# A change to a kernel

A Trainium2 kernel in Tile. Each change is traced through the code before it is run; then its result is given, and at the end why.

## The reference

~~~python
import numpy as np
import jax
import jax.numpy as jnp
def _softmax(x, axis=-1):
    return jax.nn.softmax(x, axis=axis)
def _gelu(x):
    return jax.nn.gelu(x, approximate=True)
def _silu(x):
    return jax.nn.silu(x)
def _sigmoid(x):
    return jax.nn.sigmoid(x)
def _layernorm(x, axis=-1, eps=1e-05):
    m = jnp.mean(x, axis=axis, keepdims=True)
    v = jnp.var(x, axis=axis, keepdims=True)
    return (x - m) / jnp.sqrt(v + eps)
def _scatter_add(tgt, idx, src, axis=0):
    return tgt.at[idx].add(src)
def _segment_sum(src, seg, n):
    return jax.ops.segment_sum(src, seg, n)
kernel_name = 'mk_seq_postln_d1_jaxref_r4_0c7530'
def setup_inputs(seed: int=0):
    np.random.seed(seed)
    _w = jnp.asarray
    def _L0_attn_setup():
        import jax, jax.numpy as jnp
        import numpy as np
        B, T, D = (1, 1024, 256)
        H, KD, VD = (16, 64, 64)
        MIN_THETA, MAX_THETA = (1.0, 10000.0)
        def _sin_cos(t, d, dtype):
            half = d // 2
            p = jnp.arange(half, dtype=dtype) / (half - 1)
            thetas = MIN_THETA * (MAX_THETA / MIN_THETA) ** p
            pos = jnp.arange(t, dtype=dtype)[:, None] / thetas[None, :]
            return (jnp.sin(pos), jnp.cos(pos))
        def _rope(x, sin, cos):
            d = x.shape[-1] // 2
            x_hi, x_lo = (x[..., :d], x[..., d:])
            y_lo = x_lo * cos + x_hi * sin
            y_hi = x_hi * cos - x_lo * sin
            return jnp.concatenate([y_lo, y_hi], axis=-1)
        key = jax.random.key(seed)
        k0, k1, k2 = jax.random.split(key, 3)
        x = jax.random.normal(k0, (B, T, D), dtype=jnp.float32)
        W_in = jax.random.normal(k1, ((2 * KD + VD) * H, D), dtype=jnp.float32) * 0.02
        b_in = jnp.zeros(((2 * KD + VD) * H,), dtype=jnp.float32)
        W_out = jax.random.normal(k2, (D, H * VD), dtype=jnp.float32) * 0.02
        b_out = jnp.zeros((D,), dtype=jnp.float32)
        return {'x': x, 'W_in': W_in, 'b_in': b_in, 'W_out': W_out, 'b_out': b_out}
    _L0_attn_in = _L0_attn_setup()
    def _L0_ffn_setup():
        import jax, jax.numpy as jnp
        import numpy as np
        N_EXPERTS = 16
        TOP_K = int(N_EXPERTS * 0.2)
        EPS = 1e-12
        key = jax.random.key(seed)
        ks = jax.random.split(key, 6)
        B, T, D, H, E = (4, 256, 256, 512, N_EXPERTS)
        x = jax.random.normal(ks[0], (B, T, D), dtype=jnp.float32)
        gate = jax.random.normal(ks[1], (D, E), dtype=jnp.float32)
        W1 = jax.random.normal(ks[2], (E, D, H), dtype=jnp.float32) * (1.0 / np.sqrt(D))
        b1 = jax.random.normal(ks[3], (E, H), dtype=jnp.float32) * 0.02
        W2 = jax.random.normal(ks[4], (E, H, D), dtype=jnp.float32) * (1.0 / np.sqrt(H))
        b2 = jax.random.normal(ks[5], (E, D), dtype=jnp.float32) * 0.02
        return {'x': x, 'gate': gate, 'W1': W1, 'b1': b1, 'W2': W2, 'b2': b2}
    _L0_ffn_in = _L0_ffn_setup()
    _d = {'L0_attn_x': _L0_attn_in['x'], 'L0_attn_W_in': _L0_attn_in['W_in'], 'L0_attn_b_in': _L0_attn_in['b_in'], 'L0_attn_W_out': _L0_attn_in['W_out'], 'L0_attn_b_out': _L0_attn_in['b_out'], 'L0_ffn_gate': _L0_ffn_in['gate'], 'L0_ffn_W1': _L0_ffn_in['W1'], 'L0_ffn_b1': _L0_ffn_in['b1'], 'L0_ffn_W2': _L0_ffn_in['W2'], 'L0_ffn_b2': _L0_ffn_in['b2']}
    _x0 = _d['L0_attn_x']
    _d['L0_attn_x'] = jax.random.normal(jax.random.fold_in(jax.random.key(seed), 1), (4, 1024, 256), dtype=_x0.dtype)
    del _x0
    return _d
def reference(L0_attn_x, L0_attn_W_in, L0_attn_b_in, L0_attn_W_out, L0_attn_b_out, L0_ffn_gate, L0_ffn_W1, L0_ffn_b1, L0_ffn_W2, L0_ffn_b2):
    def _L0_attn_ref(x, W_in, b_in, W_out, b_out):
        import jax, jax.numpy as jnp
        import numpy as np
        B, T, D = (1, 1024, 256)
        H, KD, VD = (16, 64, 64)
        MIN_THETA, MAX_THETA = (1.0, 10000.0)
        def _sin_cos(t, d, dtype):
            half = d // 2
            p = jnp.arange(half, dtype=dtype) / (half - 1)
            thetas = MIN_THETA * (MAX_THETA / MIN_THETA) ** p
            pos = jnp.arange(t, dtype=dtype)[:, None] / thetas[None, :]
            return (jnp.sin(pos), jnp.cos(pos))
        def _rope(x, sin, cos):
            d = x.shape[-1] // 2
            x_hi, x_lo = (x[..., :d], x[..., d:])
            y_lo = x_lo * cos + x_hi * sin
            y_hi = x_hi * cos - x_lo * sin
            return jnp.concatenate([y_lo, y_hi], axis=-1)
        b, t, _ = x.shape
        proj = x @ W_in.T + b_in
        i1, i2 = (KD * H, 2 * KD * H)
        q = proj[..., :i1].reshape(b, t, H, KD).transpose(0, 2, 1, 3)
        k = proj[..., i1:i2].reshape(b, t, H, KD).transpose(0, 2, 1, 3)
        v = proj[..., i2:].reshape(b, t, H, VD).transpose(0, 2, 1, 3)
        sin, cos = _sin_cos(t, KD, x.dtype)
        q = _rope(q, sin, cos)
        k = _rope(k, sin, cos)
        scale = 1.0 / np.sqrt(KD)
        att = jnp.einsum('bhqd,bhkd->bhqk', q, k) * jnp.asarray(scale, x.dtype)
        mask = jnp.tril(jnp.ones((t, t), dtype=bool))
        att = jnp.where(mask[None, None], att, jnp.asarray(-jnp.inf, x.dtype))
        att = jax.nn.softmax(att, axis=-1)
        y = jnp.einsum('bhqk,bhkd->bhqd', att, v)
        y = y.transpose(0, 2, 1, 3).reshape(b, t, H * VD)
        return y @ W_out.T + b_out
    def _L0_ffn_ref(x, gate, W1, b1, W2, b2):
        import jax, jax.numpy as jnp
        import numpy as np
        N_EXPERTS = 16
        TOP_K = int(N_EXPERTS * 0.2)
        EPS = 1e-12
        raw_gate = jax.nn.softmax(jnp.einsum('btd,de->bte', x, gate), axis=-1)
        _, topk_idx = jax.lax.top_k(raw_gate, TOP_K)
        mask = jax.nn.one_hot(topk_idx, raw_gate.shape[-1], dtype=raw_gate.dtype).sum(axis=2)
        gate_topk = mask * raw_gate
        gate_topk = gate_topk / jnp.maximum(jnp.sum(jnp.abs(gate_topk), axis=-1, keepdims=True), EPS)
        hidden = jax.nn.relu(jnp.einsum('btd,edh->bteh', x, W1) + b1)
        expert_out = jnp.einsum('bteh,ehd->bted', hidden, W2) + b2
        return jnp.einsum('bte,bted->btd', gate_topk, expert_out)
    x = L0_attn_x
    x = _layernorm(x + _L0_attn_ref(x, L0_attn_W_in, L0_attn_b_in, L0_attn_W_out, L0_attn_b_out), axis=-1)
    x = _layernorm(x + _L0_ffn_ref(x, L0_ffn_gate, L0_ffn_W1, L0_ffn_b1, L0_ffn_W2, L0_ffn_b2), axis=-1)
    return x
_drawn_inputs = setup_inputs
def setup_inputs(seed=0):
    import zlib
    import numpy as np
    out = dict(_drawn_inputs(seed))
    spreads = {'L0_attn_b_in': (0.0, 0.1), 'L0_attn_b_out': (0.0, 0.1)}
    factors = {'L0_ffn_b1': 5.124, 'L0_ffn_b2': 3.541}
    for name, (base, spread) in spreads.items():
        noise = np.random.default_rng([zlib.crc32(name.encode()), seed]).standard_normal(out[name].shape)
        drawn = base * np.exp(spread * noise) if base else spread * noise
        out[name] = jnp.asarray(drawn.astype(out[name].dtype))
    for name, factor in factors.items():
        out[name] = (out[name] * factor).astype(out[name].dtype)
    return out
~~~

## The kernel

This version passes the check below.

~~~python
from contextlib import ExitStack
import numpy as np
import concourse.bass as bass
import concourse.tile as tile
from concourse import mybir
from concourse._compat import with_exitstack
from concourse.bass import ds, ts
from concourse.masks import make_causal_mask, make_identity
FP = mybir.dt.float32
AF = mybir.ActivationFunctionType
ALU = mybir.AluOpType
AX = mybir.AxisListType
PSUM = bass.MemoryType.PSUM
P = 128
B, T, D = 4, 1024, 256
H, KD = 16, 64
NP = H // 2
HF = H * KD
DC = D // P
TC = T // P
NG = T // 512
NT = B * T
E, TOPK, FF = 16, 3, 512
FC = FF // P
NTC = NT // P
NTB = NT // 512
LN_EPS = 1e-5
GATE_EPS = 1e-12
NEG = -1e30
SCALE = 0.125
def layernorm(nc, pool, acc, c0, n, eps_t):
    stats = pool.tile([P, n, 6], FP, tag=f"ln_stats{n}")
    mv = pool.tile([P, n, 2], FP, tag=f"ln_mv{n}")
    for i in range(n):
        nc.vector.bn_stats(stats[:, i, :], acc[:, c0 + i, :])
    for i in range(n):
        nc.vector.bn_aggr(mv[:, i, :], stats[:, i, :])
    std = pool.tile([P, n], FP, tag=f"ln_std{n}")
    nc.scalar.activation(std, mv[:, :, 1], AF.Sqrt, bias=eps_t)
    rstd = pool.tile([P, n], FP, tag=f"ln_rstd{n}")
    nc.vector.reciprocal(rstd, std)
    for i in range(n):
        nc.vector.tensor_scalar(
            acc[:, c0 + i, :], acc[:, c0 + i, :], mv[:, i, 0:1], rstd[:, i : i + 1],
            ALU.subtract, ALU.mult,
        )
def attention(tc, acc, ident, eps_t, x, xT, w_inT, b_qk, b_v, w_outT, b_out, cos_t, sin_t):
    nc = tc.nc
    with ExitStack() as ctx:
        def pool(name, bufs, **kw):
            return ctx.enter_context(tc.tile_pool(name=name, bufs=bufs, **kw))
        cp = pool("a_const", 1)
        xp = pool("a_x", 2)
        vp = pool("a_v", 2)
        qkp = pool("a_qk", 2)
        pp = pool("a_p", 2)
        ptp = pool("a_pt", 3)
        yp = pool("a_y", 2)
        sp = pool("a_small", 4)
        ps_s = pool("ps_s", 2, space=PSUM)
        ps_t = pool("ps_t", 2, space=PSUM)
        ps_y = pool("ps_y", 1, space=PSUM)
        ps_p = pool("ps_p", 1, space=PSUM)
        xT_v = xT.rearrange("b (c p) t -> b p c t", p=P)
        w_v = w_inT.rearrange("(c p) f -> p c f", p=P)
        x_v = x.rearrange("b (c p) d -> p (b c) d", p=P)
        xts = {}
        def load_x(b):
            t = xp.tile([P, DC, T], FP, tag="xT")
            for c in range(DC):
                nc.sync.dma_start(out=t[:, c, :], in_=xT_v[b, :, c, :])
            xts[b] = t
            nc.sync.dma_start(out=acc[:, ts(b, TC), :], in_=x_v[:, ts(b, TC), :])
        wq, wk, wv = {}, {}, {}
        bqk = cp.tile([P, 2, NP], FP, tag="bqk")
        bq_s = cp.tile([P, NP], FP, tag="bq_s")
        cos = cp.tile([P, T], FP, tag="cos")
        sin = cp.tile([P, T], FP, tag="sin")
        bv = cp.tile([P, HF], FP, tag="bv")
        bo = cp.tile([P, D], FP, tag="bo")
        wo = cp.tile([P, NP, D], FP, tag="wo")
        mask = cp.tile([P, P], FP, tag="mask")
        def load_w(p):
            for n, (d, off) in enumerate(((wq, 0), (wk, HF))):
                d[p] = cp.tile([P, DC, P], FP, tag=f"w{n}_{p}", name=f"w{n}_{p}")
                nc.sync.dma_start(out=d[p], in_=w_v[:, :, ds(off + p * P, P)])
            if p % 2 == 0:
                wv[p // 2] = cp.tile([P, DC, 2 * P], FP, tag=f"wv_{p}", name=f"wv_{p}")
                nc.sync.dma_start(out=wv[p // 2], in_=w_v[:, :, ds(2 * HF + p * P, 2 * P)])
        nc.scalar.dma_start(out=bqk, in_=b_qk)
        load_w(0)
        load_x(0)
        nc.scalar.dma_start(out=cos, in_=cos_t)
        nc.scalar.dma_start(out=sin, in_=sin_t)
        nc.scalar.dma_start(out=bv, in_=b_v.partition_broadcast(P))
        nc.scalar.dma_start(out=bo, in_=b_out.partition_broadcast(P))
        make_causal_mask(nc, mask, NEG)
        nc.vector.tensor_scalar_mul(bq_s, bqk[:, 0, :], SCALE)
        for p in range(1, NP):
            load_w(p)
        nc.scalar.dma_start(out=wo, in_=w_outT.rearrange("(c p) d -> p c d", p=P))
        rot = {}
        vs = {}
        def residual(b):
            nc.gpsimd.tensor_tensor(
                acc[:, ts(b, TC), :], acc[:, ts(b, TC), :],
                bo.unsqueeze(1).to_broadcast([P, TC, D]), ALU.add,
            )
        def proj(n):
            b, p = divmod(n, NP)
            xt = xts[b]
            out = []
            for i, w in enumerate((wq[p], wk[p])):
                raw = qkp.tile([P, T], FP, tag="raw")
                for g in range(NG):
                    ps = ps_p.tile([P, 512], FP, tag="pp")
                    for c in range(DC):
                        nc.tensor.matmul(
                            ps, lhsT=w[:, c, :], rhs=xt[:, c, ts(g, 512)],
                            start=(c == 0), stop=(c == DC - 1),
                        )
                    nc.scalar.activation(
                        raw[:, ts(g, 512)], ps, AF.Identity,
                        bias=(bq_s if i == 0 else bqk[:, 1, :])[:, p : p + 1],
                        scale=SCALE if i == 0 else 1.0,
                    )
                swp = qkp.tile([P, T], FP, tag="swp")
                for r in range(4):
                    nc.sync.dma_start(out=swp[ts(r, 32), :], in_=raw[ts(r ^ 1, 32), :])
                nc.gpsimd.tensor_tensor(swp, swp, cos, ALU.mult)
                res = qkp.tile([P, T], FP, tag=f"rot{i}")
                nc.vector.tensor_tensor(res, raw, sin, ALU.mult)
                nc.gpsimd.tensor_tensor(res, res, swp, ALU.add)
                out.append(res)
            rot[n] = out
            if p % 2 == 0:
                v = vp.tile([P, TC, 2 * P], FP, tag="v")
                for cc in range(TC // 2):
                    ps = ps_p.tile([P, 2, 2 * P], FP, tag="pp")
                    for u in range(2):
                        for c in range(DC):
                            nc.tensor.matmul(
                                ps[:, u, :], lhsT=xt[:, c, ts(2 * cc + u, P)], rhs=wv[p // 2][:, c, :],
                                start=(c == 0), stop=(c == DC - 1),
                            )
                    nc.vector.tensor_tensor(
                        v[:, ts(cc, 2), :], ps,
                        bv[:, ds(p * P, 2 * P)].unsqueeze(1).to_broadcast([P, 2, 2 * P]), ALU.add,
                    )
                vs[b, p // 2] = v
        probs = {}
        def scores(n, g, i):
            q, k = rot[n]
            qc = 4 * g + i
            w = (qc + 1) * P
            tiles = []
            for hh in range(2):
                rows = ts(hh, KD)
                s = ps_s.tile([P, T], FP, tag="s")
                tiles.append(s)
                for k0 in range(0, w, 512):
                    n_k = min(512, w - k0)
                    nc.tensor.matmul(
                        s[:, ds(k0, n_k)], lhsT=q[rows, ts(qc, P)], rhs=k[rows, ds(k0, n_k)],
                        start=True, stop=True,
                    )
            for hh in range(2):
                s = tiles[hh]
                nc.vector.tensor_tensor(s[:, ts(qc, P)], s[:, ts(qc, P)], mask, ALU.add)
                nmax = sp.tile([P, 1], FP, tag="nmax")
                nc.vector.tensor_reduce(nmax, s[:, :w], AX.X, ALU.max, negate=True)
                pr = pp.tile([P, w], FP, tag=f"p{qc}", name=f"p{qc}")
                rsum = sp.tile([P, 1], FP, tag="rsum")
                nc.scalar.activation(pr, s[:, :w], AF.Exp, bias=nmax, accum_out=rsum)
                rinv = sp.tile([P, 1], FP, tag="rinv")
                nc.vector.reciprocal(rinv, rsum)
                nc.gpsimd.tensor_scalar(pr, pr, rinv, 1.0, ALU.mult, ALU.mult)
                probs[n, g, hh, i] = pr
        evac = [0]
        def av_steps(n, g):
            b, p = divmod(n, NP)
            st = {}
            def trans(hh, j):
                def go():
                    i0 = max(0, j - 4 * g)
                    tp = ps_t.tile([P, 512], FP, tag="t")
                    for i in range(i0, 4):
                        nc.tensor.transpose(tp[:, ts(i, P)], probs[n, g, hh, i][:, ts(j, P)], ident)
                    pt = ptp.tile([P, 512], FP, tag="pt")
                    if evac[0] % 2:
                        nc.vector.tensor_copy(pt[:, i0 * P :], tp[:, i0 * P :])
                    else:
                        nc.scalar.copy(pt[:, i0 * P :], tp[:, i0 * P :])
                    evac[0] += 1
                    st[hh, j] = pt
                return go
            def mul(hh, j):
                def go():
                    if "y" not in st:
                        st["y"] = ps_y.tile([P, 512], FP, tag="y", name="y_ps")
                    q0 = max(0, j - 4 * g) * P
                    nc.tensor.matmul(
                        st["y"][ts(hh, KD), q0:],
                        lhsT=vs[b, p // 2][:, j, ds((p % 2) * P + hh * KD, KD)],
                        rhs=st.pop((hh, j))[:, q0:],
                        start=(j == 0), stop=(j == 4 * g + 3),
                    )
                return go
            def close():
                yT = yp.tile([P, 512], FP, tag="yT")
                nc.scalar.copy(yT, st["y"])
                st["yT"] = yT
            def out(u):
                def go():
                    ps = ps_p.tile([P, 2, D], FP, tag="pp")
                    for v in range(2):
                        nc.tensor.matmul(
                            ps[:, v, :], lhsT=st["yT"][:, ts(2 * u + v, P)], rhs=wo[:, p, :],
                            start=True, stop=True,
                        )
                    a = acc[:, ds(b * TC + 4 * g + 2 * u, 2), :]
                    nc.vector.tensor_tensor(a, ps, a, ALU.add)
                return go
            order = [(hh, j) for hh in range(2) for j in range(4 * g + 4)]
            steps = [trans(*order[0])]
            for prev, nxt in zip(order, order[1:]):
                def both(prev=prev, nxt=nxt):
                    trans(*nxt)()
                    mul(*prev)()
                steps.append(both)
            steps.append(lambda: (mul(*order[-1])(), close()))
            return steps, [out(0), out(1)]
        n_pairs = B * NP
        proj(0)
        residual(0)
        load_x(1)
        last, outs = None, []
        for n in range(n_pairs + 1):
            if n < n_pairs:
                b, p = divmod(n, NP)
                if n + 1 < n_pairs:
                    proj(n + 1)
                if p == NP - 2 and b + 1 < B:
                    residual(b + 1)
                if p == NP - 1 and b + 2 < B:
                    load_x(b + 2)
            for g in range(NG):
                steps = last or ([], [])
                todo = steps[0]
                done_at = [len(todo) * (i + 1) // 4 for i in range(4)]
                at = 0
                for i in range(4):
                    if n < n_pairs:
                        scores(n, g, i)
                    while at < done_at[i]:
                        todo[at]()
                        at += 1
                    if outs and i < 2:
                        outs.pop(0)()
                for o in outs:
                    o()
                outs = list(steps[1])
                last = av_steps(n, g) if n < n_pairs else None
                if n >= n_pairs:
                    for o in outs:
                        o()
                    outs = []
                    break
                if g == 1 and p == 0 and b > 0:
                    layernorm(nc, sp, acc, (b - 1) * TC, TC, eps_t)
        layernorm(nc, sp, acc, (B - 1) * TC, TC, eps_t)
def moe(tc, load_expert, acc, ident, eps_t, gate_sb, b1_sb, b2_sb, rank, out):
    nc = tc.nc
    with ExitStack() as ctx:
        def pool(name, bufs, **kw):
            return ctx.enter_context(tc.tile_pool(name=name, bufs=bufs, **kw))
        cp = pool("m_const", 1)
        hp = pool("m_h", 3)
        sp = pool("m_small", 2)
        ps_h = pool("ps_h", 4, space=PSUM)
        ps_o = pool("ps_o", 3, space=PSUM)
        ps_r = pool("ps_r", 1, space=PSUM)
        xTs = []
        logits = ps_r.tile([P, NTC, E], FP, tag="logits")
        for tb in range(NTB):
            t = cp.tile([P, DC, 512], FP, tag=f"x2T{tb}", name=f"x2T{tb}")
            for c in range(DC):
                ps = ps_h.tile([P, 512], FP, tag="h")
                for u in range(4):
                    nc.tensor.transpose(ps[:, ts(u, P)], acc[:, tb * 4 + u, ts(c, P)], ident)
                if c % 2:
                    nc.vector.tensor_copy(t[:, c, :], ps)
                else:
                    nc.scalar.copy(t[:, c, :], ps)
            xTs.append(t)
            for u in range(4):
                for c in range(DC):
                    nc.tensor.matmul(
                        logits[:, tb * 4 + u, :], lhsT=t[:, c, ts(u, P)], rhs=gate_sb[:, c, :],
                        start=(c == 0), stop=(c == DC - 1),
                    )
        full = [P, NTC, E]
        def bc(t):
            return t.unsqueeze(2).to_broadcast(full)
        lg = cp.tile(full, FP, tag="lg")
        m = cp.tile([P, NTC], FP, tag="m")
        nc.vector.tensor_reduce(m, logits, AX.X, ALU.max)
        nc.vector.tensor_tensor(lg, logits, bc(m), ALU.subtract)
        pr = cp.tile(full, FP, tag="pr")
        nc.scalar.activation(pr, lg, AF.Exp)
        s = cp.tile([P, NTC], FP, tag="s")
        nc.vector.tensor_reduce(s, pr, AX.X, ALU.add)
        nc.vector.reciprocal(s, s)
        nc.vector.tensor_tensor(pr, pr, bc(s), ALU.mult)
        gates = cp.tile(full, FP, tag="gates")
        hot = cp.tile(full, FP, tag="hot")
        rank_b = rank.unsqueeze(1).to_broadcast(full)
        for r in range(TOPK):
            nc.vector.tensor_reduce(m, lg, AX.X, ALU.max)
            nc.vector.tensor_tensor(hot, lg, bc(m), ALU.is_equal)
            nc.vector.tensor_tensor(hot, hot, rank_b, ALU.mult)
            nc.vector.tensor_reduce(m, hot, AX.X, ALU.max)
            nc.vector.tensor_tensor(hot, rank_b, bc(m), ALU.is_equal)
            if r == 0:
                nc.vector.tensor_copy(gates, hot)
            else:
                nc.vector.tensor_tensor(gates, gates, hot, ALU.add)
            if r < TOPK - 1:
                nc.vector.scalar_tensor_tensor(lg, hot, -3e38, lg, ALU.mult, ALU.add)
        nc.vector.tensor_tensor(gates, gates, pr, ALU.mult)
        nc.vector.tensor_reduce(s, gates, AX.X, ALU.add)
        nc.vector.tensor_scalar_max(s, s, GATE_EPS)
        nc.vector.reciprocal(s, s)
        nc.vector.tensor_tensor(gates, gates, bc(s), ALU.mult)
        def add_b2(tb):
            gp = ps_h.tile([P, 512], FP, tag="h")
            for u in range(4):
                nc.tensor.transpose(gp[:E, ts(u, P)], gates[:, tb * 4 + u, :], ident)
            gT = sp.tile([E, 512], FP, tag="gT")
            nc.scalar.copy(gT, gp[:E, :])
            for u in range(2):
                ps = ps_o.tile([P, 2, D], FP, tag="o")
                for v in range(2):
                    nc.tensor.matmul(
                        ps[:, v, :], lhsT=gT[:, ts(2 * u + v, P)], rhs=b2_sb, start=True, stop=True
                    )
                a = acc[:, ds(tb * 4 + 2 * u, 2), :]
                nc.vector.tensor_tensor(a, ps, a, ALU.add)
        def hidden(e, w1, tb):
            h = hp.tile([P, FC, 512], FP, tag="h")
            for f in range(FC):
                ps = ps_h.tile([P, 512], FP, tag="h")
                for c in range(DC):
                    nc.tensor.matmul(
                        ps, lhsT=w1[:, c, ts(f, P)], rhs=xTs[tb][:, c, :],
                        start=(c == 0), stop=(c == DC - 1),
                    )
                nc.scalar.activation(h[:, f, :], ps, AF.Relu, bias=b1_sb[:, e, f : f + 1])
            return h
        def combine(e, w2, tb, h):
            for u in range(2):
                ps = ps_o.tile([P, 2, D], FP, tag="o")
                for v in range(2):
                    for f in range(FC):
                        nc.tensor.matmul(
                            ps[:, v, :], lhsT=h[:, f, ts(2 * u + v, P)], rhs=w2[:, f, :],
                            start=(f == 0), stop=(f == FC - 1),
                        )
                for v in range(2):
                    c = tb * 4 + 2 * u + v
                    nc.vector.scalar_tensor_tensor(
                        acc[:, c, :], ps[:, v, :], gates[:, c, e : e + 1], acc[:, c, :],
                        ALU.mult, ALU.add,
                    )
        out_v = out.rearrange("b (c p) d -> p (b c) d", p=P)
        def finish(tb):
            layernorm(nc, sp, acc, tb * 4, 4, eps_t)
            nc.sync.dma_start(out=out_v[:, ts(tb, 4), :], in_=acc[:, ts(tb, 4), :])
        prev = None
        for e in range(E):
            w1, w2 = load_expert(e)
            for tb in range(NTB):
                h = hidden(e, w1, tb)
                if prev is not None:
                    combine(*prev)
                    if prev[0] == E - 1:
                        finish(prev[2])
                if e == 0:
                    add_b2(tb)
                prev = (e, w2, tb, h)
        combine(*prev)
        finish(prev[2])
@with_exitstack
def block_kernel(
    ctx, tc, x, xT, w_inT, b_qk, b_v, w_outT, b_out, cos_t, sin_t, gate, w1, b1, w2, b2, rank_t, out
):
    nc = tc.nc
    cp = ctx.enter_context(tc.tile_pool(name="const", bufs=1))
    wpool = ctx.enter_context(tc.tile_pool(name="experts", bufs=2))
    ident = cp.tile([P, P], FP, tag="ident")
    make_identity(nc, ident)
    eps_t = cp.tile([P, 1], FP, tag="eps")
    nc.vector.memset(eps_t, LN_EPS)
    acc = cp.tile([P, NTC, D], FP, tag="acc")
    w1_v = w1.rearrange("e (c p) f -> e p c f", p=P)
    w2_v = w2.rearrange("e (c p) d -> e p c d", p=P)
    def load_expert(e):
        a = wpool.tile([P, DC, FF], FP, tag="w1", name="w1")
        b = wpool.tile([P, FC, D], FP, tag="w2", name="w2")
        nc.sync.dma_start(out=a, in_=w1_v[e])
        nc.sync.dma_start(out=b, in_=w2_v[e])
        return a, b
    attention(tc, acc, ident, eps_t, x, xT, w_inT, b_qk, b_v, w_outT, b_out, cos_t, sin_t)
    gate_sb = cp.tile([P, DC, E], FP, tag="gate")
    nc.scalar.dma_start(out=gate_sb, in_=gate.rearrange("(c p) e -> p c e", p=P))
    b1_sb = cp.tile([P, E, FC], FP, tag="b1")
    nc.scalar.dma_start(out=b1_sb, in_=b1)
    b2_sb = cp.tile([E, D], FP, tag="b2")
    nc.scalar.dma_start(out=b2_sb, in_=b2)
    rank = cp.tile([P, E], FP, tag="rank")
    nc.scalar.dma_start(out=rank, in_=rank_t.partition_broadcast(P))
    moe(tc, load_expert, acc, ident, eps_t, gate_sb, b1_sb, b2_sb, rank, out)
def rope_tables():
    half = KD // 2
    p = np.arange(half, dtype=np.float32) / np.float32(half - 1)
    thetas = np.float32(1.0) * np.float32(10000.0) ** p
    pos = np.arange(T, dtype=np.float32)[:, None] / thetas[None, :]
    sin, cos = np.sin(pos).T, np.cos(pos).T
    return (
        np.ascontiguousarray(np.concatenate([cos] * 4), dtype=np.float32),
        np.ascontiguousarray(np.concatenate([sin, -sin] * 2), dtype=np.float32),
    )
def kernel(**inputs):
    import concourse.bacc as bacc
    from concourse.bass_utils import run_bass_kernel_spmd
    i = {k: np.asarray(v) for k, v in inputs.items()}
    x, b_in = i["L0_attn_x"], i["L0_attn_b_in"]
    cos_t, sin_t = rope_tables()
    given = {
        "x": x,
        "xT": x.transpose(0, 2, 1),
        "w_inT": i["L0_attn_W_in"].T,
        "b_qk": b_in[: 2 * HF].reshape(2, NP, P).transpose(2, 0, 1),
        "b_v": b_in[2 * HF :],
        "w_outT": i["L0_attn_W_out"].T,
        "b_out": i["L0_attn_b_out"],
        "cos": cos_t,
        "sin": sin_t,
        "gate": i["L0_ffn_gate"],
        "w1": i["L0_ffn_W1"],
        "b1": i["L0_ffn_b1"].reshape(E, FC, P).transpose(2, 0, 1),
        "w2": i["L0_ffn_W2"],
        "b2": i["L0_ffn_b2"],
        "rank": np.arange(E, 0, -1, dtype=np.float32),
    }
    nc = bacc.Bacc("TRN2", target_bir_lowering=False, num_devices=1)
    arrays, args = {}, []
    for name, a in given.items():
        a = np.ascontiguousarray(a)
        arrays[f"in_{name}_dram"] = a
        args.append(
            nc.dram_tensor(f"in_{name}_dram", a.shape, mybir.dt.from_np(a.dtype), kind="ExternalInput").ap()
        )
    args.append(nc.dram_tensor("out_0_dram", (B, T, D), FP, kind="ExternalOutput").ap())
    with tile.TileContext(nc) as tc:
        block_kernel(tc, *args)
    r = run_bass_kernel_spmd(nc, [arrays], core_ids=[0])
    return r.results[0]["out_0_dram"]
~~~

## The check

Each version is built for the chip and then run in the instruction-level simulator with its race detector on. The run must end, and the outputs must be finite and agree with the reference within bounds. A version can fail by a data race, a semaphore race, a deadlock, NaN or inf, wrong values, a read of memory that it has not written, or a refusal by the build. The simulator fills memory that was never written with NaN and refuses most reads of bytes that still belong to an earlier tile. Tile gives a tile its slot at its first write; tiles of one tag take their slots in the order in which the code first writes them, while other ready work may be reordered; a deadlock over slots is found when the kernel is built. The race detector takes semaphore waits and drains, with what follows from them, as order. Queue order serves between TensorE's matmuls and transposes, except in the row-tile case below; on another engine it does not order a compute instruction's write after an earlier compute instruction's read, whatever the distance. It also counts as data races, when nothing orders them, two engines on one PSUM bank and 32-partition quadrant, reads included; two matmuls from different row tiles of one tiling mode into one bank and quadrant; and two Pool instructions in which different Q7 cores both read or both write the same 16 partitions, the cores being counted from each operand's start partition. A wait on an engine's compute instruction covers its earlier compute instructions. Most reads of SBUF or PSUM bytes last written under another tensor's name are refused, padding included.

## Change 1, to the kernel above

~~~diff
--- before.py
+++ after.py
@@ -7,6 +7,7 @@
 from concourse.bass import ds, ts
 from concourse.masks import make_causal_mask, make_identity
 FP = mybir.dt.float32
+I32 = mybir.dt.int32
 AF = mybir.ActivationFunctionType
 ALU = mybir.AluOpType
 AX = mybir.AxisListType
@@ -27,6 +28,15 @@
 LN_EPS = 1e-5
 GATE_EPS = 1e-12
 NEG = -1e30
+S_BITS = 8
+S = 1 << S_BITS
+SH = S // P
+NTILE = (TOPK * NT + E * (S - 1)) // S
+NSLOT = NTILE * S
+W2_AT = DC * FF
+B1_AT = W2_AT + FC * D
+B2_AT = B1_AT + FC
+WROW = B2_AT + D
 SCALE = 0.125
 def layernorm(nc, pool, acc, c0, n, eps_t):
     stats = pool.tile([P, n, 6], FP, tag=f"ln_stats{n}")
@@ -269,30 +279,39 @@
                 if g == 1 and p == 0 and b > 0:
                     layernorm(nc, sp, acc, (b - 1) * TC, TC, eps_t)
         layernorm(nc, sp, acc, (B - 1) * TC, TC, eps_t)
-def moe(tc, load_expert, acc, ident, eps_t, gate_sb, b1_sb, b2_sb, rank, out):
+def moe(tc, acc, ident, eps_t, gate_sb, rank, iotas, wall, out):
     nc = tc.nc
     with ExitStack() as ctx:
         def pool(name, bufs, **kw):
             return ctx.enter_context(tc.tile_pool(name=name, bufs=bufs, **kw))
         cp = pool("m_const", 1)
-        hp = pool("m_h", 3)
+        rp = pool("m_route", 1)
+        xtp = pool("m_xT", 2)
+        wp = pool("m_w", 3)
+        xp = pool("m_x", 3)
+        xgp = pool("m_xg", 2)
+        hp = pool("m_h", 2)
+        yp = pool("m_y", 2)
+        gp = pool("m_g", 6)
         sp = pool("m_small", 2)
-        ps_h = pool("ps_h", 4, space=PSUM)
-        ps_o = pool("ps_o", 3, space=PSUM)
+        dp = pool("m_dram", 1, space=bass.MemoryType.DRAM)
+        ps_t = pool("ps_t", 2, space=PSUM)
+        ps_h = pool("ps_h", 3, space=PSUM)
+        ps_o = pool("ps_o", 2, space=PSUM)
         ps_r = pool("ps_r", 1, space=PSUM)
-        xTs = []
-        logits = ps_r.tile([P, NTC, E], FP, tag="logits")
+        xs = dp.tile([NSLOT, D], FP, tag="xs", name="xs")
+        ys = dp.tile([NSLOT, D], FP, tag="ys", name="ys")
+        logits = ps_r.tile([P, NTC, E], FP, tag="r", name="logits")
         for tb in range(NTB):
-            t = cp.tile([P, DC, 512], FP, tag=f"x2T{tb}", name=f"x2T{tb}")
+            t = xtp.tile([P, DC, 512], FP, tag="x2T", name="x2T")
             for c in range(DC):
-                ps = ps_h.tile([P, 512], FP, tag="h")
+                ps = ps_t.tile([P, 512], FP, tag="t")
                 for u in range(4):
                     nc.tensor.transpose(ps[:, ts(u, P)], acc[:, tb * 4 + u, ts(c, P)], ident)
                 if c % 2:
                     nc.vector.tensor_copy(t[:, c, :], ps)
                 else:
                     nc.scalar.copy(t[:, c, :], ps)
-            xTs.append(t)
             for u in range(4):
                 for c in range(DC):
                     nc.tensor.matmul(
@@ -302,124 +321,205 @@
         full = [P, NTC, E]
         def bc(t):
             return t.unsqueeze(2).to_broadcast(full)
-        lg = cp.tile(full, FP, tag="lg")
-        m = cp.tile([P, NTC], FP, tag="m")
+        lg = rp.tile(full, FP, tag="lg")
+        m = rp.tile([P, NTC], FP, tag="m")
         nc.vector.tensor_reduce(m, logits, AX.X, ALU.max)
         nc.vector.tensor_tensor(lg, logits, bc(m), ALU.subtract)
-        pr = cp.tile(full, FP, tag="pr")
+        pr = rp.tile(full, FP, tag="pr")
         nc.scalar.activation(pr, lg, AF.Exp)
-        s = cp.tile([P, NTC], FP, tag="s")
+        s = rp.tile([P, NTC], FP, tag="s")
         nc.vector.tensor_reduce(s, pr, AX.X, ALU.add)
         nc.vector.reciprocal(s, s)
         nc.vector.tensor_tensor(pr, pr, bc(s), ALU.mult)
-        gates = cp.tile(full, FP, tag="gates")
-        hot = cp.tile(full, FP, tag="hot")
+        gr = cp.tile([P, TOPK, NTC], FP, tag="gr")
+        tmp = rp.tile(full, FP, tag="tmp")
+        picks = rp.tile(full, FP, tag="picks")
+        hots = []
         rank_b = rank.unsqueeze(1).to_broadcast(full)
         for r in range(TOPK):
+            hot = rp.tile(full, FP, tag=f"hot{r}", name=f"hot{r}")
             nc.vector.tensor_reduce(m, lg, AX.X, ALU.max)
             nc.vector.tensor_tensor(hot, lg, bc(m), ALU.is_equal)
             nc.vector.tensor_tensor(hot, hot, rank_b, ALU.mult)
             nc.vector.tensor_reduce(m, hot, AX.X, ALU.max)
             nc.vector.tensor_tensor(hot, rank_b, bc(m), ALU.is_equal)
             if r == 0:
-                nc.vector.tensor_copy(gates, hot)
+                nc.vector.tensor_copy(picks, hot)
             else:
-                nc.vector.tensor_tensor(gates, gates, hot, ALU.add)
+                nc.vector.tensor_tensor(picks, picks, hot, ALU.add)
             if r < TOPK - 1:
                 nc.vector.scalar_tensor_tensor(lg, hot, -3e38, lg, ALU.mult, ALU.add)
-        nc.vector.tensor_tensor(gates, gates, pr, ALU.mult)
-        nc.vector.tensor_reduce(s, gates, AX.X, ALU.add)
+            nc.vector.tensor_tensor(tmp, hot, pr, ALU.mult)
+            nc.vector.tensor_reduce(gr[:, r, :], tmp, AX.X, ALU.add)
+            hots.append(hot)
+        nc.vector.tensor_tensor(s, gr[:, 0, :], gr[:, 1, :], ALU.add)
+        nc.vector.tensor_tensor(s, s, gr[:, 2, :], ALU.add)
         nc.vector.tensor_scalar_max(s, s, GATE_EPS)
         nc.vector.reciprocal(s, s)
-        nc.vector.tensor_tensor(gates, gates, bc(s), ALU.mult)
-        def add_b2(tb):
-            gp = ps_h.tile([P, 512], FP, tag="h")
-            for u in range(4):
-                nc.tensor.transpose(gp[:E, ts(u, P)], gates[:, tb * 4 + u, :], ident)
-            gT = sp.tile([E, 512], FP, tag="gT")
-            nc.scalar.copy(gT, gp[:E, :])
-            for u in range(2):
-                ps = ps_o.tile([P, 2, D], FP, tag="o")
-                for v in range(2):
+        nc.vector.tensor_tensor(
+            gr, gr, s.unsqueeze(1).to_broadcast([P, TOPK, NTC]), ALU.mult
+        )
+        before = ps_h.tile(full, FP, tag="h", name="before")
+        nc.tensor.matmul(before, lhsT=iotas["tri"], rhs=picks, start=True, stop=True)
+        total = ps_h.tile(full, FP, tag="h", name="total")
+        nc.tensor.matmul(total, lhsT=iotas["ones"], rhs=picks, start=True, stop=True)
+        tot = rp.tile([P, E, NTC], FP, tag="tot")
+        nc.vector.tensor_copy(tot, total.rearrange("p c e -> p e c"))
+        zeros = rp.tile([P, E * NTC], FP, tag="zeros")
+        nc.vector.memset(zeros, 0.0)
+        upto = rp.tile([P, E, NTC], FP, tag="upto")
+        nc.vector.tensor_tensor_scan(
+            upto.rearrange("p e c -> p (e c)"), tot.rearrange("p e c -> p (e c)"), zeros,
+            0.0, ALU.add, ALU.add,
+        )
+        nc.vector.tensor_tensor(tot, upto, tot, ALU.subtract)
+        first = rp.tile([P, E], FP, tag="first")
+        nc.vector.tensor_copy(first, tot[:, :, 0])
+        count = rp.tile([P, E], FP, tag="count")
+        nc.vector.tensor_tensor(count, upto[:, :, NTC - 1], first, ALU.subtract)
+        padded = rp.tile([P, E], I32, tag="padded")
+        nc.vector.tensor_scalar_add(count, count, float(S - 1))
+        nc.vector.tensor_copy(padded, count)
+        nc.vector.tensor_scalar(
+            padded, padded, S_BITS, S_BITS, ALU.logical_shift_right, ALU.logical_shift_left
+        )
+        nc.vector.tensor_copy(count, padded)
+        end = rp.tile([P, E], FP, tag="end")
+        nc.vector.tensor_tensor_scan(end, count, zeros[:, :E], 0.0, ALU.add, ALU.add)
+        nc.vector.tensor_tensor(count, end, count, ALU.subtract)
+        nc.vector.tensor_tensor(count, count, first, ALU.subtract)
+        nc.vector.tensor_tensor(
+            tot, tot, count.unsqueeze(2).to_broadcast([P, E, NTC]), ALU.add
+        )
+        slot = rp.tile(full, FP, tag="slot")
+        nc.vector.tensor_tensor(slot, before, tot.rearrange("p e c -> p c e"), ALU.add)
+        slots = cp.tile([P, TOPK, NTC], I32, tag="slots")
+        for r in range(TOPK):
+            nc.vector.tensor_tensor(tmp, hots[r], slot, ALU.mult)
+            nc.vector.tensor_reduce(m, tmp, AX.X, ALU.add)
+            nc.vector.tensor_copy(slots[:, r, :], m)
+        for c in range(NTC):
+            for r in range(TOPK):
+                i = nc.gpsimd.indirect_dma_start(
+                    out=xs, out_offset=bass.IndirectOffsetOnAxis(ap=slots[:, r, c : c + 1], axis=0),
+                    in_=acc[:, c, :], in_offset=None,
+                )
+                tc.declare_no_dep(i.ins, group="scatter", reason="the rows of two scatters differ")
+                tc.add_to_no_dep_group("scatter", i.ins)
+        of_tile = rp.tile([P, NTILE, E], FP, tag="of_tile")
+        nc.vector.tensor_tensor(
+            of_tile, end.unsqueeze(1).to_broadcast([P, NTILE, E]),
+            iotas["tile"].unsqueeze(2).to_broadcast([P, NTILE, E]), ALU.is_le,
+        )
+        et = rp.tile([P, NTILE], FP, tag="et")
+        nc.vector.tensor_reduce(et, of_tile, AX.X, ALU.add)
+        nc.vector.tensor_scalar(et, et, float(E - 1), float(P), ALU.min, ALU.mult)
+        w_row = cp.tile([P, NTILE], I32, tag="w_row")
+        nc.vector.tensor_scalar_add(et, et, iotas["part"])
+        nc.vector.tensor_copy(w_row, et)
+        xs_v = xs.rearrange("(t h p) d -> t p h d", p=P, h=SH)
+        ys_v = ys.rearrange("(t h p) d -> t p h d", p=P, h=SH)
+        st = {}
+        def load(t):
+            w = wp.tile([P, WROW], FP, tag="w", name="w")
+            nc.gpsimd.indirect_dma_start(
+                out=w, out_offset=None, in_=wall,
+                in_offset=bass.IndirectOffsetOnAxis(ap=w_row[:, t : t + 1], axis=0),
+            )
+            x = xp.tile([P, SH, D], FP, tag="x", name="x")
+            nc.sync.dma_start(out=x, in_=xs_v[t])
+            st[t] = [w, x]
+        def turn(t):
+            x = st[t][1]
+            ps = ps_t.tile([P, DC, S], FP, tag="t")
+            for c in range(DC):
+                for h in range(SH):
+                    nc.tensor.transpose(ps[:, c, ts(h, P)], x[:, h, ts(c, P)], ident)
+            xg = xgp.tile([P, DC, S], FP, tag="xg")
+            nc.vector.tensor_copy(xg, ps)
+            st[t].append(xg)
+        def hidden(t):
+            w, _, xg = st[t]
+            hid = hp.tile([P, FC, S], FP, tag="hid")
+            for f0 in range(0, FC, 2):
+                ps = ps_h.tile([P, 2, S], FP, tag="h")
+                for f in range(f0, f0 + 2):
+                    for c in range(DC):
+                        nc.tensor.matmul(
+                            ps[:, f - f0, :], lhsT=w[:, ds(c * FF + f * P, P)], rhs=xg[:, c, :],
+                            start=(c == 0), stop=(c == DC - 1),
+                        )
+                for f in range(f0, f0 + 2):
+                    nc.scalar.activation(
+                        hid[:, f, :], ps[:, f - f0, :], AF.Relu, bias=w[:, ds(B1_AT + f, 1)]
+                    )
+            st[t].append(hid)
+        def expert_out(t):
+            w, _, _, hid = st.pop(t)
+            ps = ps_o.tile([P, SH, D], FP, tag="o")
+            for h in range(SH):
+                for f in range(FC):
                     nc.tensor.matmul(
-                        ps[:, v, :], lhsT=gT[:, ts(2 * u + v, P)], rhs=b2_sb, start=True, stop=True
-                    )
-                a = acc[:, ds(tb * 4 + 2 * u, 2), :]
-                nc.vector.tensor_tensor(a, ps, a, ALU.add)
-        def hidden(e, w1, tb):
-            h = hp.tile([P, FC, 512], FP, tag="h")
-            for f in range(FC):
-                ps = ps_h.tile([P, 512], FP, tag="h")
-                for c in range(DC):
-                    nc.tensor.matmul(
-                        ps, lhsT=w1[:, c, ts(f, P)], rhs=xTs[tb][:, c, :],
-                        start=(c == 0), stop=(c == DC - 1),
-                    )
-                nc.scalar.activation(h[:, f, :], ps, AF.Relu, bias=b1_sb[:, e, f : f + 1])
-            return h
-        def combine(e, w2, tb, h):
-            for u in range(2):
-                ps = ps_o.tile([P, 2, D], FP, tag="o")
-                for v in range(2):
-                    for f in range(FC):
-                        nc.tensor.matmul(
-                            ps[:, v, :], lhsT=h[:, f, ts(2 * u + v, P)], rhs=w2[:, f, :],
-                            start=(f == 0), stop=(f == FC - 1),
-                        )
-                for v in range(2):
-                    c = tb * 4 + 2 * u + v
-                    nc.vector.scalar_tensor_tensor(
-                        acc[:, c, :], ps[:, v, :], gates[:, c, e : e + 1], acc[:, c, :],
-                        ALU.mult, ALU.add,
-                    )
+                        ps[:, h, :], lhsT=hid[:, f, ts(h, P)], rhs=w[:, ds(W2_AT + f * D, D)],
+                        start=(f == 0), stop=(f == FC - 1),
+                    )
+            y = yp.tile([P, SH, D], FP, tag="y")
+            nc.vector.tensor_tensor(
+                y, ps, w[:, ds(B2_AT, D)].unsqueeze(1).to_broadcast([P, SH, D]), ALU.add
+            )
+            nc.sync.dma_start(out=ys_v[t], in_=y)
+        load(0)
+        load(1)
+        turn(0)
+        for t in range(NTILE):
+            if t + 2 < NTILE:
+                load(t + 2)
+            if t + 1 < NTILE:
+                turn(t + 1)
+            hidden(t)
+            if t > 0:
+                expert_out(t - 1)
+        expert_out(NTILE - 1)
         out_v = out.rearrange("b (c p) d -> p (b c) d", p=P)
-        def finish(tb):
-            layernorm(nc, sp, acc, tb * 4, 4, eps_t)
-            nc.sync.dma_start(out=out_v[:, ts(tb, 4), :], in_=acc[:, ts(tb, 4), :])
-        prev = None
-        for e in range(E):
-            w1, w2 = load_expert(e)
-            for tb in range(NTB):
-                h = hidden(e, w1, tb)
-                if prev is not None:
-                    combine(*prev)
-                    if prev[0] == E - 1:
-                        finish(prev[2])
-                if e == 0:
-                    add_b2(tb)
-                prev = (e, w2, tb, h)
-        combine(*prev)
-        finish(prev[2])
+        for c in range(NTC):
+            for r in range(TOPK):
+                g = gp.tile([P, D], FP, tag="g")
+                nc.gpsimd.indirect_dma_start(
+                    out=g, out_offset=None, in_=ys,
+                    in_offset=bass.IndirectOffsetOnAxis(ap=slots[:, r, c : c + 1], axis=0),
+                )
+                nc.vector.scalar_tensor_tensor(
+                    acc[:, c, :], g, gr[:, r, c : c + 1], acc[:, c, :], ALU.mult, ALU.add
+                )
+            if c % 4 == 3:
+                layernorm(nc, sp, acc, c - 3, 4, eps_t)
+                nc.sync.dma_start(out=out_v[:, ds(c - 3, 4), :], in_=acc[:, ds(c - 3, 4), :])
 @with_exitstack
 def block_kernel(
-    ctx, tc, x, xT, w_inT, b_qk, b_v, w_outT, b_out, cos_t, sin_t, gate, w1, b1, w2, b2, rank_t, out
+    ctx, tc, x, xT, w_inT, b_qk, b_v, w_outT, b_out, cos_t, sin_t, gate, wall, rank_t, tile_t, part_t, tri_t, out
 ):
     nc = tc.nc
     cp = ctx.enter_context(tc.tile_pool(name="const", bufs=1))
-    wpool = ctx.enter_context(tc.tile_pool(name="experts", bufs=2))
     ident = cp.tile([P, P], FP, tag="ident")
     make_identity(nc, ident)
     eps_t = cp.tile([P, 1], FP, tag="eps")
     nc.vector.memset(eps_t, LN_EPS)
     acc = cp.tile([P, NTC, D], FP, tag="acc")
-    w1_v = w1.rearrange("e (c p) f -> e p c f", p=P)
-    w2_v = w2.rearrange("e (c p) d -> e p c d", p=P)
-    def load_expert(e):
-        a = wpool.tile([P, DC, FF], FP, tag="w1", name="w1")
-        b = wpool.tile([P, FC, D], FP, tag="w2", name="w2")
-        nc.sync.dma_start(out=a, in_=w1_v[e])
-        nc.sync.dma_start(out=b, in_=w2_v[e])
-        return a, b
     attention(tc, acc, ident, eps_t, x, xT, w_inT, b_qk, b_v, w_outT, b_out, cos_t, sin_t)
     gate_sb = cp.tile([P, DC, E], FP, tag="gate")
     nc.scalar.dma_start(out=gate_sb, in_=gate.rearrange("(c p) e -> p c e", p=P))
-    b1_sb = cp.tile([P, E, FC], FP, tag="b1")
-    nc.scalar.dma_start(out=b1_sb, in_=b1)
-    b2_sb = cp.tile([E, D], FP, tag="b2")
-    nc.scalar.dma_start(out=b2_sb, in_=b2)
     rank = cp.tile([P, E], FP, tag="rank")
     nc.scalar.dma_start(out=rank, in_=rank_t.partition_broadcast(P))
-    moe(tc, load_expert, acc, ident, eps_t, gate_sb, b1_sb, b2_sb, rank, out)
+    tile_i = cp.tile([P, NTILE], FP, tag="tile_i")
+    nc.scalar.dma_start(out=tile_i, in_=tile_t.partition_broadcast(P))
+    part_i = cp.tile([P, 1], FP, tag="part_i")
+    nc.scalar.dma_start(out=part_i, in_=part_t)
+    tri = cp.tile([P, P], FP, tag="tri")
+    nc.scalar.dma_start(out=tri, in_=tri_t)
+    ones = cp.tile([P, P], FP, tag="ones")
+    nc.vector.memset(ones, 1.0)
+    iotas = {"tile": tile_i, "part": part_i, "tri": tri, "ones": ones}
+    moe(tc, acc, ident, eps_t, gate_sb, rank, iotas, wall, out)
 def rope_tables():
     half = KD // 2
     p = np.arange(half, dtype=np.float32) / np.float32(half - 1)
@@ -430,6 +530,14 @@
         np.ascontiguousarray(np.concatenate([cos] * 4), dtype=np.float32),
         np.ascontiguousarray(np.concatenate([sin, -sin] * 2), dtype=np.float32),
     )
+def expert_rows(w1, b1, w2, b2):
+    rows = [
+        w1.reshape(E, DC, P, FF).transpose(0, 2, 1, 3).reshape(E, P, DC * FF),
+        w2.reshape(E, FC, P, D).transpose(0, 2, 1, 3).reshape(E, P, FC * D),
+        b1.reshape(E, FC, P).transpose(0, 2, 1),
+        np.broadcast_to(b2[:, None, :], (E, P, D)),
+    ]
+    return np.concatenate(rows, axis=2).reshape(E * P, WROW)
 def kernel(**inputs):
     import concourse.bacc as bacc
     from concourse.bass_utils import run_bass_kernel_spmd
@@ -447,11 +555,11 @@
         "cos": cos_t,
         "sin": sin_t,
         "gate": i["L0_ffn_gate"],
-        "w1": i["L0_ffn_W1"],
-        "b1": i["L0_ffn_b1"].reshape(E, FC, P).transpose(2, 0, 1),
-        "w2": i["L0_ffn_W2"],
-        "b2": i["L0_ffn_b2"],
+        "wall": expert_rows(i["L0_ffn_W1"], i["L0_ffn_b1"], i["L0_ffn_W2"], i["L0_ffn_b2"]),
         "rank": np.arange(E, 0, -1, dtype=np.float32),
+        "tile": (np.arange(NTILE) * S).astype(np.float32),
+        "part": np.arange(P, dtype=np.float32)[:, None],
+        "tri": np.triu(np.ones((P, P), np.float32), 1),
     }
     nc = bacc.Bacc("TRN2", target_bir_lowering=False, num_devices=1)
     arrays, args = {}, []
~~~

### Trace

1. Hunks in order.
- Constants: `I32`, S=256, SH=2, NTILE=(3·4096+16·255)//256=16368//256=63, NSLOT=16128, W2_AT=1024, B1_AT=2048, B2_AT=2052, WROW=2308.
- `moe` pools: new SBUF pools, a DRAM pool with `xs` and `ys` of [16128,256], PSUM pools ps_t 2, ps_h 3, ps_o 2, ps_r 1. `x2T` becomes one tag with 2 slots.
- Routing: `hot0..2`, `picks`, `gr`, two matmuls `before` and `total` on tag "h", scans, `padded` (I32), `slots` (I32).
- 96 indirect scatters of `acc` rows into `xs`, placed in a no-dep group.
- `of_tile`, `et`, `w_row`: the expert for each slot tile.
- Pipeline `load`/`turn`/`hidden`/`expert_out` over 63 tiles, writing `ys`.
- 96 indirect gathers from `ys`, layernorm, store.
- `block_kernel` and host: `wall`, `tile`, `part`, `tri`, `ones`. The expert pool and `b1_sb`, `b2_sb` are removed.

2. PSUM banks. Tag "t": [P,512] and [P,2,256] fp32, 2 KiB each, 2 banks. Tag "h": [P,32,16] and [P,2,256], one bank each, 3 banks. Tag "o": [P,2,256], 2 banks. `logits`: 1 bank. Total 8 of 8. `before` and `total` each have 512 output columns, one bank per matmul. Both are live together in 2 of the 3 "h" slots; `total` is released after the copy to `tot`, `before` after `slot`. Neither depends on a later "h" tile.

3. SBUF per partition. const: acc 32 KiB plus about 2 KiB. m_route: eleven 2 KiB tiles (lg, pr, tmp, picks, three hots, tot, zeros, upto, slot) = 22 KiB, `of_tile` 63·16·4=4032 B, small tiles about 1 KiB. xT 2×4, w 3×9232 B ≈ 27 KiB, x 3×2, xg 2×2, hid 2×4, y 2×2, g 6×1. The sum is near 125 KiB, far below about 208 KiB. The attention phase loses the 16 KiB expert pool.

4. `x2T` with 2 slots. Its only readers now are the logits matmuls of the same `tb`; `xTs` is gone. Trip tb=2 takes the slot of tb=0 after those matmuls, so no cycle forms.

5. Slot arithmetic. `tri[k,m]=1` for k<m, so `before[m,c,e]` counts picks of expert e in chunk c on partitions below m. `total` gives the chunk count on every partition. `upto` is the inclusive scan over (e,c); `upto - tot` is exclusive. `first[e]` is the exclusive prefix at c=0, and `count = upto[:,:,31] - first` is n_e. Adding 255, shifting right and left by 8 rounds n_e up to a multiple of 256. `end` is the inclusive scan, `end - count` the padded start. After subtracting `first`, `tot` holds padded start plus picks in earlier chunks. So expert e fills rows [start_e, start_e+n_e), each once. The padded sum is a multiple of 256 and at most 16368, so at most 16128: indices stay in bounds. All values are below 2^24 and exact in fp32.

6. Operand legality. `slot = before + tot` and `y = ps + bias` each take one PSUM input. GpSimd touches only SBUF and DRAM, and the Trainium skill page "DMA: Bandwidth & Descriptors" names GpSimd as the issuer of indirect DMAs and requires unique scatter indices within one DMA; step 5 gives uniqueness. On whether the builder accepts a shift pair on I32 with integer immediates, or the calls `declare_no_dep` and `add_to_no_dep_group`, the Trainium skill does not say; the verdict does not rest on them.

7. Scatters. Instruction (c,r) writes 128 rows of `xs`. The group drops the edges of the 96 DMAs against each other. Do two write the same bytes? Step 5 shows every (token, pick) has its own row, so the bytes differ. They read `acc` after the last attention layernorm and `slots` after its copies, both tracked tiles.

8. Who writes `xs` before `nc.sync.dma_start(out=x, in_=xs_v[t])`? `xs = dp.tile([NSLOT, D], ...)` is a fresh DRAM tile. The only writers are the scatters: 96×128 = 12288 rows. The loads for t=0..62 read rows [256t, 256t+256), all 16128 rows. 16128−12288 = 3840 rows are read and never written. No memset or fill of `xs` appears; `zeros` feeds only the scans. This holds for any routing, because the count is fixed.

9. Where it is first met. Expert 0 owns tiles from 0. With n_0 near the mean 768, say 800, the padded size is 1024: t=0,1,2 are full, and t=3 holds rows 768..799 written and 800..1023 not. So within the first few trips a load reads unwritten rows. At the end, with an average pad near 128 per expert, the padded sum is about 14336 = 56 tiles, and tiles 56..62 are wholly unwritten. The load is a plain DMA of a fixed range, with no predicate.

10. Following the bytes. The unwritten rows hold the NaN fill. Row (h,p) lands in `x[p,h,:]`. `turn` passes it through `nc.tensor.transpose(ps[:, c, ts(h, P)], x[:, h, ts(c, P)], ident)`, so NaN enters PSUM and `xg`, then the `hidden` matmuls, `Relu`, `expert_out`, and rows of `ys`. In `hidden` a token is a moving column and in `expert_out` an output partition, so those matmuls keep NaN to the pad slots. The final gathers use `slots` only, so pad rows of `ys` are not fetched. If the transpose is evaluated as a product with the identity, 0×NaN spreads to valid tokens in the same 128-row block and reaches the output. Either way the unwritten read comes earlier, and NaN is present on the way.

11. Weights. `et` counts experts with `end[e] <= 256t`, which is the owner of tile t; `min(·,15)·128 + p` stays within the 2048 rows of `wall`. For t=62, all 16 ends may pass, giving 15 after the clamp. Offsets `c*FF+f*P`, `W2_AT+f*D`, `B1_AT+f`, `B2_AT` match the concatenation in `expert_rows`.

12. Slots in the pipeline. Tag "w" has 3 slots. Trip 0 has w0,w1,w2 live. Trip 1 issues `load(3)`, which needs w0's slot; w0 is released by `expert_out(0)`, written later in that trip. Is that a cycle? `expert_out(0)` needs hid0 and an "o" slot, not w3. `turn(2)` needs x2 and xg0's slot, freed by `hidden(0)`. The x3 load on SP needs x0's slot, freed by `turn(0)`, and not w3. The GpSimd queue holds only weight gathers here, so the w3 gather stalls until `expert_out(0)` ends and then runs. The last trips issue no loads. No deadlock follows.

13. Accumulation. In `hidden` and `expert_out`, two groups share a bank, but each closes before the next `start=True`, which clears bits and leaves data. The gate weights `gr` are normalised by their sum, and b2 is added before weighting, as in the reference.

14. Weighing. Space, banks, indices and slot order close. The scatters write disjoint rows. One fault is certain on every schedule and every routing: the loads of `xs_v[t]` cover 16128 rows of which 12288 were written. It is met at the first tile with padding, before any NaN is computed from it. If the simulator only hands back the fill, the same fault shows as NaN in `turn` or `hidden`. The forecast is a read of memory never written, with NaN as the second form.

Verdict before the run: it reads memory that it has not written, or goes out of bounds (chance of passing: 12 in 100).

### Result

The version produced NaN or inf.

~~~text
NonfiniteError: xs_13889 has 44800 nan elements, 68.359375%
~~~

## Trying a fix

Step 8 found it: 3840 rows of `xs` are loaded but never scattered. `xs_13889` is that tile; one load spans 65536 elements, so 44800 NaN are 175 of 256 rows, 68.359375%. The repair must write every row before the scatters; `zeros` already holds one load's shape.

~~~diff
--- before.py
+++ after.py
@@ -368,4 +368,7 @@
         zeros = rp.tile([P, E * NTC], FP, tag="zeros")
         nc.vector.memset(zeros, 0.0)
+        xs_v = xs.rearrange("(t h p) d -> t p h d", p=P, h=SH)
+        for t in range(NTILE):
+            nc.sync.dma_start(out=xs_v[t], in_=zeros.rearrange("p (h d) -> p h d", h=SH))
         upto = rp.tile([P, E, NTC], FP, tag="upto")
         nc.vector.tensor_tensor_scan(
@@ -418,5 +421,4 @@
         nc.vector.tensor_scalar_add(et, et, iotas["part"])
         nc.vector.tensor_copy(w_row, et)
-        xs_v = xs.rearrange("(t h p) d -> t p h d", p=P, h=SH)
         ys_v = ys.rearrange("(t h p) d -> t p h d", p=P, h=SH)
         st = {}
~~~

The 63 stores cover all 16128 rows, and `zeros` has 512 = 2·256 columns, so no space is added. Padding stays finite through both matmuls, and `ys` is written whole. The fills are outside the group "scatter", so each scatter should wait for them. The risk is that the dropped edges among scatters leave a later one unordered after the fills, or that a race shows further on. Chance of passing: 77 in 100.

The patched version passed the check.

The pass bears out the cause: with every row of `xs` filled, the check, race detector included, found nothing more, so the ordering risk in the forecast did not show. It was not run on a chip. The patch cures the fault. All 96 scatters are now meant to follow the 63 fills, which also write the 12288 rows that scatters overwrite. `ys` needs no fill: 63 stores cover its 16128 rows.

## Why change 1 failed

The deciding rule comes from the message: NaN in the part of `xs` being read stops the run, whether or not it would reach the output. The earlier passing kernel has no `xs`; it took every token through every expert from transposes of `acc`, so no padded rows existed.

On a chip (not run), finite stale rows would stay in pad slots, which the gathers by `slots` do not fetch. The Trainium skill page "TensorE: Matmul & The Clock Gate" describes a transpose as a matmul against identity; whether stale NaN would spread to real tokens there was not tested, so harm is unsettled.

The trace in hindsight. The forecast was right in its cause: step 8 decided it, and its counts hold. The run reported the form that step 14 ranked second, NaN, and not a refused read.

Step 14 is false in "shows as NaN in `turn` or `hidden`": the message names `xs` itself, likely at the load. Step 9's 800 picks were an example; the reported tile has 81 written rows, and the message does not name the expert.

Step 6's doubts on the I32 shifts and the no-dep calls are settled: the build accepted them. Step 10's question of NaN spreading through the transpose stays open. The trace named no second fault, and the patched version showed none.

To carry over. When a change scatters rows by index into a padded DRAM scratch tile and then loads it back in fixed whole tiles, count rows written against rows read. Close any gap before the loads: fill it, with a fill that also covers scattered rows ordered before the scatters, or do not load those rows. NaN in the loaded part of the scratch tile can stop the run even if the pad rows are later discarded.
